# A change to a kernel

A Trainium2 kernel in Tile for eight cores. Each change is traced through the code before it is run; then its result is given, and at the end why.

## The inputs

From the reference program:

~~~python
kernel_name = 'mk_sandwich_d1_jaxref_r8_fd0450'
~~~

The reference program's inputs, by name, type and shape, before any split over the cores:

~~~text
L0_attn_hidden_states: bfloat16 [2, 512, 512]
L0_attn_in_proj_w: bfloat16 [18560, 512]
L0_attn_conv_w: bfloat16 [10240, 1, 4]
L0_attn_conv_b: bfloat16 [10240]
L0_attn_dt_bias: bfloat16 [128]
L0_attn_D: bfloat16 [128]
L0_attn_norm_w: bfloat16 [8192]
L0_attn_out_proj_w: bfloat16 [512, 8192]
L0_ffn_w1: bfloat16 [1376, 512]
L0_ffn_w3: bfloat16 [1376, 512]
L0_ffn_w2: bfloat16 [512, 1376]
L0_ffn_lora_A1: bfloat16 [16, 512]
L0_ffn_lora_B1: bfloat16 [1376, 16]
L0_ffn_lora_A3: bfloat16 [16, 512]
L0_ffn_lora_B3: bfloat16 [1376, 16]
L0_ffn_lora_A2: bfloat16 [16, 1376]
L0_ffn_lora_B2: bfloat16 [512, 16]
~~~

## The kernel

This version passes the check below.

~~~python
import concourse.bass as bass
from concourse import mybir
from concourse.kernels.custom_comms.mesh import tile_mesh_allgather_device, tile_mesh_alltoall_device
BF = mybir.dt.bfloat16
F32 = mybir.dt.float32
I32 = mybir.dt.int32
ALU = mybir.AluOpType
ACT = mybir.ActivationFunctionType
ALL8 = ("core_a", "core_b", "hbm")
GROUPS = [list(range(8))]
EPS = 1e-5
def input_shard_spec():
    return {
        "L0_attn_dt_bias": (ALL8,),
        "L0_attn_D": (ALL8,),
        "L0_attn_norm_w": (ALL8,),
        "L0_attn_out_proj_w": (None, ALL8),
    }
def kernel(tc, ins, outs):
    with tc.manual_schedule():
        body(tc, ins, outs)
def body(tc, ins, outs):
    nc = tc.nc
    V, S, G, PE, SP = nc.vector, nc.scalar, nc.gpsimd, nc.tensor, nc.sync
    hs = ins["L0_attn_hidden_states"].rearrange("b s d -> (b s) d")
    win = ins["L0_attn_in_proj_w"]
    convw = ins["L0_attn_conv_w"].rearrange("c o k -> c (o k)")
    convb = ins["L0_attn_conv_b"]
    wo = ins["L0_attn_out_proj_w"]
    w1, w3, w2 = ins["L0_ffn_w1"], ins["L0_ffn_w3"], ins["L0_ffn_w2"]
    out = outs[0].rearrange("b s d -> (b s) d")
    pid_sp = SP.partition_id()
    pid_g = G.partition_id()
    pid_v = V.partition_id()
    with tc.sbuf_pool(name="con", bufs=1) as con, tc.sbuf_pool(name="wk", bufs=2) as wk, \
            tc.psum_pool(name="ps", bufs=1) as ps:
        def bank(shape, dt=F32):
            return ps.tile(shape, dt, name="bk", tag="bk", bufs=8)
        def h2k(shape, dt=BF, name="h2"):
            return wk.tile(shape, dt, name=name, tag="h2", bufs=8)
        S.preload_act_table_set("natural_log_exp_and_others")
        xr = con.tile([128, 8, 512], BF, name="xr", tag="xr")
        hs_t = hs.rearrange("(t p) d -> p t d", p=128)
        for i in range(4):
            (SP if i < 2 else S).dma_start(out=xr[:, 2 * i:2 * i + 2, :], in_=hs_t[:, 2 * i:2 * i + 2, :])
        ident = con.tile([128, 128], BF, name="ident")
        tri = con.tile([128, 128], BF, name="tri")
        tri32 = con.tile([128, 128], F32, name="tri32")
        trigt = con.tile([128, 128], BF, name="trigt")
        ones32 = con.tile([128, 128], F32, name="ones32")
        iot = con.tile([128, 128], I32, name="iot")
        V.memset(ident[:], 1.0)
        V.memset(tri[:], 1.0)
        V.memset(trigt[:], 1.0)
        V.memset(ones32[:], 1.0)
        eps_t = con.tile([128, 1], F32, name="eps_t")
        V.memset(eps_t[:], EPS)
        nh = con.tile([128, 1], F32, name="nh")
        V.memset(nh[:], -0.5)
        G.affine_select(out=ident[:], in_=ident[:], pattern=[[-1, 128]], compare_op=ALU.is_equal, fill=0.0, base=0, channel_multiplier=1)
        G.affine_select(out=tri[:], in_=tri[:], pattern=[[1, 128]], compare_op=ALU.is_ge, fill=0.0, base=0, channel_multiplier=-1)
        G.affine_select(out=trigt[:], in_=trigt[:], pattern=[[-1, 128]], compare_op=ALU.is_ge, fill=0.0, base=-1, channel_multiplier=1)
        G.iota(iot[:], pattern=[[1, 128]], base=1, channel_multiplier=0)
        V.tensor_copy(tri32[:], tri[:])
        aneg = con.tile([128, 16], F32, name="aneg")
        V.tensor_scalar(aneg[:], iot[:, bass.ds(pid_v * 16, 16)], -1.0, None, op0=ALU.mult)
        wdt = con.tile([128, 4, 16], BF, name="wdt")
        wbc = con.tile([128, 2, 4, 128], BF, name="wbc")
        wx = con.tile([128, 2, 4, 512], BF, name="wx", tag="wx")
        wg = con.tile([128, 2, 4, 512], BF, name="wg", tag="wg")
        woT = con.tile([128, 8, 512], BF, name="woT")
        w1T = con.tile([128, 4, 1376], BF, name="w1T")
        w3T = con.tile([128, 4, 1376], BF, name="w3T")
        w2T = con.tile([128, 11, 512], BF, name="w2T")
        a1s = con.tile([128, 4, 16], BF, name="a1s")
        a3s = con.tile([128, 4, 16], BF, name="a3s")
        a2s = con.tile([128, 11, 16], BF, name="a2s")
        cw = con.tile([128, 10, 4], BF, name="cw")
        cb = con.tile([128, 10], BF, name="cb")
        dtb = con.tile([128, 16], BF, name="dtb")
        dd = con.tile([128, 16], BF, name="dd")
        nw = con.tile([128, 8], BF, name="nw")
        bcat = con.tile([128, 11, 32], BF, name="bcat")
        b2s = con.tile([128, 4, 16], BF, name="b2s")
        x_own = [con.tile([64, 512], BF, name="x_own%d" % b) for b in range(2)]
        TR = SP.dma_start_transpose
        with nc.allow_non_contiguous_dma(reason="small params"):
            G.dma_start(out=cw[:, 0:8, :], in_=convw[bass.ds(pid_g * 1024, 1024), :].rearrange("(c p) k -> p c k", p=128))
            G.dma_start(out=cw[:, 8, :], in_=convw[bass.ds(pid_g * 128 + 8192, 128), :])
            G.dma_start(out=cw[:, 9, :], in_=convw[bass.ds(pid_g * 128 + 9216, 128), :])
            G.dma_start(out=cb[:, 0:8], in_=convb[bass.ds(pid_g * 1024, 1024)].rearrange("(c p) -> p c", p=128))
            G.dma_start(out=cb[:, 8:9], in_=convb[bass.ds(pid_g * 128 + 8192, 128)].unsqueeze(1))
            G.dma_start(out=cb[:, 9:10], in_=convb[bass.ds(pid_g * 128 + 9216, 128)].unsqueeze(1))
            TR(out=wdt[:], in_=win[bass.ds(pid_sp * 16 + 18432, 16), :])
            SP.dma_start(out=dtb[:], in_=ins["L0_attn_dt_bias"][:].unsqueeze(0).to_broadcast([128, 16]))
            TR(out=wbc[:, 0], in_=win[bass.ds(pid_sp * 128 + 16384, 128), :])
            TR(out=wbc[:, 1], in_=win[bass.ds(pid_sp * 128 + 17408, 128), :])
            for i in range(2):
                TR(out=wx[:, i], in_=win[bass.ds(pid_sp * 1024 + 8192 + 512 * i, 512), :])
            for i in range(2):
                TR(out=wg[:, i], in_=win[bass.ds(pid_sp * 1024 + 512 * i, 512), :])
            SP.dma_start(out=dd[:], in_=ins["L0_attn_D"][:].unsqueeze(0).to_broadcast([128, 16]))
            SP.dma_start(out=nw[:], in_=ins["L0_attn_norm_w"].rearrange("(k p) -> p k", p=128))
            TR(out=woT[:], in_=wo[:])
            TR(out=w1T[:], in_=w1[:])
            TR(out=w3T[:], in_=w3[:])
            TR(out=w2T[:, 0:10, :], in_=w2[:, 0:1280])
            TR(out=w2T[:, 10:11, :], in_=w2[:, 1248:1376])
            TR(out=a1s[:], in_=ins["L0_ffn_lora_A1"][:])
            TR(out=a3s[:], in_=ins["L0_ffn_lora_A3"][:])
            TR(out=a2s[:, 0:10, :], in_=ins["L0_ffn_lora_A2"][:, 0:1280])
            TR(out=a2s[:, 10:11, :], in_=ins["L0_ffn_lora_A2"][:, 1248:1376])
            for o, nm in ((0, "L0_ffn_lora_B1"), (16, "L0_ffn_lora_B3")):
                SP.dma_start(out=bcat[:, 0:10, o:o + 16], in_=ins[nm][0:1280, :].rearrange("(j p) r -> p j r", p=128))
                SP.dma_start(out=bcat[:, 10, o:o + 16], in_=ins[nm][1248:1376, :])
            SP.dma_start(out=b2s[:], in_=ins["L0_ffn_lora_B2"].rearrange("(j p) r -> p j r", p=128))
            for b in range(2):
                for c in range(4):
                    SP.dma_start(out=x_own[b][16 * c:16 * c + 16, :], in_=hs[bass.ds(pid_sp * 16 + (b * 512 + c * 128), 16), :])
        hT = con.tile([128, 4, 1024], BF, name="hT")
        def ln_pair(i):
            mv = wk.tile([128, 2, 2], F32, name="mvp")
            for j in range(2):
                st = wk.tile([128, 6], F32, name="st")
                V.bn_stats(st[:], xr[:, 2 * i + j, :])
                V.bn_aggr(mv[:, j, :], st[:])
            rs = wk.tile([128, 2], F32, name="rsp")
            S.activation(rs[:], mv[:, :, 1], ACT.Ln, bias=eps_t[:])
            S.activation(rs[:], rs[:], ACT.Exp, scale=-0.5)
            for j in range(2):
                t = 2 * i + j
                xn = h2k([128, 512], name="xn")
                V.tensor_scalar(xn[:], xr[:, t, :], mv[:, j, 0:1], rs[:, j:j + 1], op0=ALU.subtract, op1=ALU.mult)
                pt = bank([128, 4, 128], BF)
                for k in range(4):
                    PE.transpose(pt[:, k, :], xn[:, k * 128:(k + 1) * 128], ident[:])
                S.copy(hT[:, :, t * 128:(t + 1) * 128], pt[:])
        dt = con.tile([128, 8, 16], F32, name="dt")
        dA = con.tile([128, 8, 16], F32, name="dA")
        ee = con.tile([128, 3, 8, 16], F32, name="ee")
        def dt_a(b):
            bs = slice(b * 4, b * 4 + 4)
            pdt = bank([128, 4, 16])
            for t in range(4):
                for k in range(4):
                    PE.matmul(pdt[:, t, :], lhsT=hT[:, k, (b * 4 + t) * 128:(b * 4 + t + 1) * 128], rhs=wdt[:, k, :], start=(k == 0), stop=(k == 3))
            z = wk.tile([128, 4, 16], F32, name="z")
            V.tensor_tensor(z[:], pdt[:], dtb[:].unsqueeze(1).to_broadcast([128, 4, 16]), op=ALU.add)
            az = wk.tile([128, 4, 16], F32, name="az")
            V.scalar_tensor_tensor(az[:], z[:], -1.0, z[:], op0=ALU.mult, op1=ALU.max)
            S.activation(az[:], az[:], ACT.Exp, scale=-1.0)
            S.activation(az[:], az[:], ACT.Ln, bias=1.0)
            V.scalar_tensor_tensor(dt[:, bs], z[:], 0.0, az[:], op0=ALU.max, op1=ALU.add)
            V.tensor_scalar(dt[:, bs], dt[:, bs], 0.001, 100.0, op0=ALU.max, op1=ALU.min)
            V.tensor_tensor(dA[:, bs], dt[:, bs], aneg[:].unsqueeze(1).to_broadcast([128, 4, 16]), op=ALU.mult)
        def dt_b(b):
            bs = slice(b * 4, b * 4 + 4)
            pcs = bank([128, 2, 64])
            dAf = dA[:, bs].rearrange("p t h -> p (t h)")
            PE.matmul(pcs[:, 0, :], lhsT=tri32[:], rhs=dAf, start=True, stop=True)
            PE.matmul(pcs[:, 1, :], lhsT=ones32[:], rhs=dAf, start=True, stop=True)
            cs = wk.tile([128, 2, 64], F32, name="cs")
            V.tensor_copy(cs[:], pcs[:])
            S.activation(ee[:, 0:2, bs], cs[:].rearrange("p a (t h) -> p a t h", h=16), ACT.Exp)
            dif = wk.tile([128, 4, 16], F32, name="dif")
            V.tensor_tensor(dif[:].rearrange("p t h -> p (t h)"), cs[:, 1, :], cs[:, 0, :], op=ALU.subtract)
            S.activation(ee[:, 2, bs], dif[:], ACT.Exp)
            V.tensor_tensor(ee[:, 2, bs], ee[:, 2, bs], dt[:, bs], op=ALU.mult)
        Rt, Lt = {}, {}
        def rmat(t, eng):
            for q in range(2):
                R = wk.tile([128, 8, 128], BF, name="R", bufs=3)
                Rt[t, q] = R
                if eng is V:
                    for h in range(8):
                        V.tensor_scalar(R[:, h, :], tri[:], dA[:, t, q * 8 + h:q * 8 + h + 1], None, op0=ALU.mult)
                else:
                    G.tensor_tensor(R[:], tri[:].unsqueeze(1).to_broadcast([128, 8, 128]),
                                    dA[:, t, q * 8:q * 8 + 8].unsqueeze(2).to_broadcast([128, 8, 128]), op=ALU.mult)
        def seg(t, q):
            if q == 0:
                Lt[t] = wk.tile([128, 16, 128], BF, name="L", bufs=5)
            pg = bank([128, 4, 128])
            PE.matmul(pg[:].rearrange("p h l -> p (h l)"), lhsT=trigt[:], rhs=Rt[t, q // 2][:, (q % 2) * 4:(q % 2) * 4 + 4, :], start=True, stop=True)
            S.activation(Lt[t][:, q * 4:q * 4 + 4, :], pg[:], ACT.Exp)
        acc = {}
        P4 = [con.tile([128, 516], BF, name="P%d" % i) for i in range(4)]
        pctr = [0]
        Pof = {}
        def proj(b, ct):
            pp = bank([128, 512])
            for k in range(4):
                w = wbc[:, ct - 8, k, :] if ct >= 8 else wx[:, ct // 4, k, (ct % 4) * 128:(ct % 4 + 1) * 128]
                PE.matmul(pp[:], lhsT=w, rhs=hT[:, k, b * 512:(b + 1) * 512], start=(k == 0), stop=(k == 3))
            P = P4[pctr[0] % 4]
            pctr[0] += 1
            S.copy(P[:, 4:516], pp[:])
            Pof[b, ct] = P
        def conv(b, ct):
            P = Pof[b, ct]
            if ct >= 8:
                if ct == 8:
                    acc[b, 'bc'] = wk.tile([128, 2, 512], BF, name="accbc", bufs=1)
                a = acc[b, 'bc'][:, ct - 8, :]
            else:
                acc[b, ct] = wk.tile([128, 512], BF, name="acc", bufs=9)
                a = acc[b, ct][:]
            V.tensor_scalar(a, P[:, 4:516], cwf[:, ct, 3:4], cbf[:, ct:ct + 1], op0=ALU.mult, op1=ALU.add)
            for k in range(3):
                tm = wk.tile([128, 512], BF, name="tm", bufs=2)
                V.tensor_scalar(tm[:], P[:, 1 + k:513 + k], cwf[:, ct, k:k + 1], None, op0=ALU.mult)
                V.tensor_tensor(a, a, tm[:], op=ALU.add)
        bcT, btok, xtok, sg = {}, {}, {}, {}
        def bc_silu(b):
            bcT[b] = wk.tile([128, 2, 512], BF, name="bcT")
            btok[b] = wk.tile([128, 4, 128], BF, name="btok")
            S.activation(bcT[b][:], acc[b, 'bc'][:], ACT.Silu)
            pt = bank([128, 4, 128], BF)
            for t in range(4):
                PE.transpose(pt[:, t, :], bcT[b][:, 0, t * 128:(t + 1) * 128], ident[:])
            V.tensor_copy(btok[b][:], pt[:])
        def xT(b, i):
            if i == 0:
                xtok[b] = con.tile([128, 4, 1024], BF, name="xtok%d" % b, tag=("xtok", "wx")[b])
            pt = bank([128, 4, 2, 128], BF)
            for j in range(2):
                for t in range(4):
                    PE.transpose(pt[:, t, j, :], acc[b, 2 * i + j][:, t * 128:(t + 1) * 128], ident[:])
            S.activation(xtok[b][:, :, i * 256:(i + 1) * 256], pt[:].rearrange("p t j c -> p t (j c)"), ACT.Silu)
        def gate(t, j):
            if j == 0:
                sg[t] = wk.tile([128, 1024], BF, name="sg", bufs=5)
            pp = bank([128, 512])
            for k in range(4):
                PE.matmul(pp[:], lhsT=hT[:, k, t * 128:(t + 1) * 128], rhs=wg[:, j, k, :], start=(k == 0), stop=(k == 3))
            S.activation(sg[t][:, j * 512:(j + 1) * 512], pp[:], ACT.Silu)
        DI = con.tile([128, 16, 128], BF, name="DI")
        def make_di():
            G.tensor_tensor(DI[:], ident[:].unsqueeze(1).to_broadcast([128, 16, 128]),
                            dd[:].unsqueeze(2).to_broadcast([128, 16, 128]), op=ALU.mult)
        xd, xw, tm2, prev, ygs, ygTs, sss = {}, {}, {}, {}, {}, {}, {}
        def s1(b, c):
            t = b * 4 + c
            tk = slice(c * 128, (c + 1) * 128)
            pcb = bank([128, 128])
            PE.matmul(pcb[:], lhsT=bcT[b][:, 0, tk], rhs=bcT[b][:, 1, tk], start=True, stop=True)
            cbm = wk.tile([128, 128], BF, name="cbm")
            V.tensor_tensor(cbm[:], pcb[:], tri[:], op=ALU.mult)
            V.tensor_tensor(Lt[t][:], Lt[t][:], cbm[:].unsqueeze(1).to_broadcast([128, 16, 128]), op=ALU.mult)
            xt = xtok[b][:, c, :].rearrange("p (h d) -> p h d", d=64)
            if c < 3:
                xw[t] = h2k([128, 16, 64], name="xw")
                G.tensor_tensor(xw[t][:], xt, ee[:, 2, t, :].unsqueeze(2).to_broadcast([128, 16, 64]), op=ALU.mult)
            xd[t] = h2k([128, 16, 64], name="xd")
            G.tensor_tensor(xd[t][:], xt, dt[:, t, :].unsqueeze(2).to_broadcast([128, 16, 64]), op=ALU.mult)
        def stt(b, c):
            t = b * 4 + c
            np_ = wk.tile([128, 1024], BF, name="prev", bufs=3)
            if c > 0:
                tm2 = h2k([128, 16, 64], name="tm2")
                G.tensor_tensor(tm2[:], prev[t - 1][:].rearrange("p (h d) -> p h d", d=64),
                                ee[:, 1, t, :].unsqueeze(2).to_broadcast([128, 16, 64]), op=ALU.mult)
                tm2f = tm2[:].rearrange("p h d -> p (h d)")
            xwf = xw[t][:].rearrange("p h d -> p (h d)")
            for j in range(2):
                sl = slice(j * 512, (j + 1) * 512)
                pst = bank([128, 512])
                PE.matmul(pst[:], lhsT=btok[b][:, c, :], rhs=xwf[:, sl], start=True, stop=True)
                if c == 0:
                    S.copy(np_[:, sl], pst[:])
                else:
                    V.tensor_tensor(np_[:, sl], pst[:], tm2f[:, sl], op=ALU.add)
            prev[t] = np_
        pys, pos = {}, {}
        def s2(b, c):
            t = b * 4 + c
            tk = slice(c * 128, (c + 1) * 128)
            for j in range(2):
                if c > 0:
                    po = bank([128, 512])
                    PE.matmul(po[:], lhsT=bcT[b][:, 1, tk], rhs=prev[t - 1][:, j * 512:(j + 1) * 512], start=True, stop=True)
                    pos[t, j] = po
            for j in range(2):
                py = bank([128, 512])
                for i in range(8):
                    h = j * 8 + i
                    o = py[:, i * 64:(i + 1) * 64]
                    PE.matmul(o, lhsT=DI[:, h, :], rhs=xtok[b][:, c, h * 64:(h + 1) * 64], start=True, stop=False)
                    PE.matmul(o, lhsT=Lt[t][:, h, :], rhs=xd[t][:, h, :], start=False, stop=True)
                pys[t, j] = py
        def s3(b, c):
            t = b * 4 + c
            yg = h2k([128, 1024], name="yg")
            ygs[t] = yg
            t1 = h2k([128, 16, 64], name="t1") if c > 0 else None
            for j in range(2):
                if c > 0:
                    V.tensor_tensor(t1[:, j * 8:j * 8 + 8, :], pos[t, j][:].rearrange("p (h d) -> p h d", d=64),
                                    ee[:, 0, t, j * 8:j * 8 + 8].unsqueeze(2).to_broadcast([128, 8, 64]), op=ALU.mult)
            for j in range(2):
                sl = slice(j * 512, (j + 1) * 512)
                if c > 0:
                    V.tensor_tensor(yg[:, sl], pys[t, j][:], t1[:, j * 8:j * 8 + 8, :].rearrange("p h d -> p (h d)"), op=ALU.add)
                else:
                    V.tensor_tensor(yg[:, sl], pys[t, j][:], sg[t][:, sl], op=ALU.mult)
            if c > 0:
                V.tensor_tensor(yg[:], yg[:], sg[t][:], op=ALU.mult)
        def s4(b, c):
            t = b * 4 + c
            yg = ygs[t]
            pt = bank([128, 8, 128], BF)
            for k in range(8):
                PE.transpose(pt[:, k, :], yg[:, k * 128:(k + 1) * 128], ident[:])
            sq = h2k([128, 1024], name="sq")
            ss = wk.tile([128, 1], F32, name="ss")
            S.activation(sq[:], yg[:], ACT.Square, accum_out=ss[:])
            ygT = h2k([128, 8, 128], name="ygT")
            ygTs[t] = ygT
            S.copy(ygT[:], pt[:])
            r1 = wk.tile([128, 1], F32, name="r1", bufs=3)
            sss[t] = r1
            V.tensor_scalar(r1[:], ss[:], 1.0 / 1024.0, EPS, op0=ALU.mult, op1=ALU.add)
            G.tensor_tensor(r1[:], r1[:], nh[:], op=ALU.pow)
        def s5(b, c):
            t = b * 4 + c
            pout = bank([128, 512])
            for k in range(8):
                PE.matmul(pout[:], lhsT=ygTs[t][:, k, :], rhs=woT[:, k, :], start=(k == 0), stop=(k == 7))
            part = wk.tile([128, 512], BF, name="part", bufs=2)
            S.activation(part[:], pout[:], ACT.Copy, scale=sss[t][:, 0:1])
            o = recv[64 * b + 16 * c:64 * b + 16 * c + 16]
            cc.remote_dma_broadcast_einops(o, part[:], remote_sem=cc.sems[b], rearrange="R (S p) f -> S p R f")
        aT = con.tile([128, 2, 4, 128], BF, name="aT")
        a2T = con.tile([128, 11, 128], BF, name="a2T")
        bT = con.tile([128, 1408], BF, name="bT")
        b2T = con.tile([128, 512], BF, name="b2T")
        def prep0():
            G.memset(aT[:], 0.0)
            G.memset(a2T[:], 0.0)
            G.memset(bT[:], 0.0)
            G.memset(b2T[:], 0.0)
        def prep1():
            for k in range(8):
                V.tensor_scalar(woT[:, k, :], woT[:, k, :], nwf[:, k:k + 1], None, op0=ALU.mult)
        def prep2():
            V.tensor_copy(aT[:, 0, :, 0:16], a1s[:])
            V.tensor_copy(aT[:, 1, :, 16:32], a3s[:])
            V.tensor_copy(a2T[:, :, 0:16], a2s[:])
            for j0 in range(0, 11, 6):
                n = min(6, 11 - j0)
                pt = bank([32, 6, 128], BF)
                for j in range(n):
                    PE.transpose(pt[:, j, :], bcat[:, j0 + j, :], ident[:])
                V.tensor_scalar(bT[0:32, j0 * 128:(j0 + n) * 128], pt[:, 0:n, :].rearrange("p j c -> p (j c)"), 2.0, None, op0=ALU.mult)
            pt = bank([16, 4, 128], BF)
            for j in range(4):
                PE.transpose(pt[:, j, :], b2s[:, j, :], ident[:])
            V.tensor_scalar(b2T[0:16, :], pt[:].rearrange("p j c -> p (j c)"), 2.0, None, op0=ALU.mult)
        F = {}
        def rstd_small(src):
            st = wk.tile([64, 6], F32, name="st6")
            V.bn_stats(st[:], src)
            mv = wk.tile([64, 2], F32, name="mv6")
            V.bn_aggr(mv[:], st[:])
            rs = wk.tile([64, 1], F32, name="rs6")
            V.tensor_scalar(rs[:], mv[:, 1:2], EPS, None, op0=ALU.add)
            G.tensor_tensor(rs[:], rs[:], nh[0:64], op=ALU.pow)
            return mv, rs
        def f0(b):
            cc.wait_inc(cc.sems[b], 64, acquire=[recv[64 * b:64 * b + 64]])
            po = bank([64, 512])
            for r in range(8):
                PE.matmul(po[:], lhsT=ident[64 * b:64 * b + 64, 64 * b:64 * b + 64], rhs=recv[64 * b:64 * b + 64, r, :], start=(r == 0), stop=(r == 7))
            mv, rs = rstd_small(po[:])
            x1 = wk.tile([64, 512], F32, name="x1")
            V.tensor_scalar(x1[:], po[:], mv[:, 0:1], rs[:, 0:1], op0=ALU.subtract, op1=ALU.mult)
            V.tensor_tensor(x1[:], x1[:], x_own[b][:], op=ALU.add)
            mv, rs = rstd_small(x1[:])
            hn = h2k([64, 512], name="hn")
            V.tensor_scalar(hn[:], x1[:], mv[:, 0:1], rs[:, 0:1], op0=ALU.subtract, op1=ALU.mult)
            F[b, 'x1'], F[b, 'hn'] = x1, hn
        def f1(b):
            pt = bank([128, 4, 64], BF)
            for k in range(4):
                PE.transpose(pt[:, k, :], F[b, 'hn'][:, k * 128:(k + 1) * 128], ident[0:64, 0:64])
            h2T = wk.tile([128, 4, 64], BF, name="h2T")
            V.tensor_copy(h2T[:], pt[:])
            pu = bank([128, 2, 64])
            for m in range(2):
                for k in range(4):
                    PE.matmul(pu[:, m, :], lhsT=aT[:, m, k, :], rhs=h2T[:, k, :], start=(k == 0), stop=(k == 3))
            u = wk.tile([128, 2, 64], BF, name="u")
            V.tensor_copy(u[:], pu[:])
            F[b, 'h2T'], F[b, 'u'] = h2T, u
        def f2(b, i):
            j0 = i * 4
            n = min(4, 11 - j0)
            h2T, u = F[b, 'h2T'], F[b, 'u']
            if i == 0:
                F[b, 'g'] = h2k([128, 11, 64], name="g")
            g = F[b, 'g']
            pf = bank([128, 2, 4, 64])
            for m, wT in ((0, w1T), (1, w3T)):
                for j in range(j0, j0 + n):
                    c0 = min(j * 128, 1248)
                    o = pf[:, m, j - j0, :]
                    for k in range(4):
                        PE.matmul(o, lhsT=wT[:, k, c0:c0 + 128], rhs=h2T[:, k, :], start=(k == 0), stop=False)
                    PE.matmul(o, lhsT=bT[:, j * 128:(j + 1) * 128], rhs=u[:, m, :], start=False, stop=True)
            sl = wk.tile([128, 4, 64], BF, name="sl")
            S.activation(sl[:, 0:n, :], pf[:, 0, 0:n, :], ACT.Silu)
            V.tensor_tensor(g[:, j0:j0 + n, :], pf[:, 1, 0:n, :], sl[:, 0:n, :], op=ALU.mult)
            if i == 2:
                V.memset(g[0:32, 10, :], 0.0)
        def f3(b):
            g = F[b, 'g']
            pf2 = bank([64, 512])
            for j in range(11):
                PE.matmul(pf2[:], lhsT=g[:, j, :], rhs=w2T[:, j, :], start=(j == 0), stop=False)
            pv = bank([128, 64])
            for j in range(11):
                PE.matmul(pv[:], lhsT=a2T[:, j, :], rhs=g[:, j, :], start=(j == 0), stop=(j == 10))
            vv = wk.tile([128, 64], BF, name="vv")
            V.tensor_copy(vv[:], pv[:])
            PE.matmul(pf2[:], lhsT=vv[:], rhs=b2T[:], start=False, stop=True)
            F[b, 'pf2'] = pf2
        def f4(b):
            pf2 = F[b, 'pf2']
            mv, rs = rstd_small(pf2[:])
            ln2 = h2k([64, 512], F32, name="ln2")
            V.tensor_scalar(ln2[:], pf2[:], mv[:, 0:1], rs[:, 0:1], op0=ALU.subtract, op1=ALU.mult)
            fin = h2k([64, 512], name="fin")
            V.tensor_tensor(fin[:], ln2[:], F[b, 'x1'][:], op=ALU.add)
            cc.remote_dma_broadcast_einops(every[64 * b:64 * b + 64], fin[:], remote_sem=cc.sems[2 + b], repeat="R p f -> S p R f")
        def f5(b):
            cc.wait_inc(cc.sems[2 + b], 16, acquire=[every[64 * b:64 * b + 64]])
            ov = out.rearrange("(b c r p) d -> b c p r d", b=2, c=4, r=8)
            for c in range(4):
                SP.dma_start(out=ov[b, c], in_=every[64 * b + 16 * c:64 * b + 16 * c + 16])
        cwf = con.tile([128, 10, 4], F32, name="cwf")
        cbf = con.tile([128, 10], F32, name="cbf")
        nwf = con.tile([128, 8], F32, name="nwf")
        for p_ in P4:
            V.memset(p_[:, 0:4], 0.0)
        ln_pair(0)
        ln_pair(1)
        V.tensor_copy(cwf[:], cw[:])
        V.tensor_copy(cbf[:], cb[:])
        dt_a(0)
        proj(0, 8)
        proj(0, 9)
        rmat(0, V)
        rmat(1, G)
        conv(0, 8)
        dt_b(0)
        proj(0, 0)
        conv(0, 9)
        seg(0, 0)
        seg(0, 1)
        ln_pair(2)
        seg(0, 2)
        seg(0, 3)
        proj(0, 1)
        rmat(2, G)
        conv(0, 0)
        ln_pair(3)
        proj(0, 2)
        conv(0, 1)
        for q in range(4):
            seg(1, q)
        dt_a(1)
        proj(0, 3)
        conv(0, 2)
        rmat(3, G)
        dt_b(1)
        proj(0, 4)
        conv(0, 3)
        for q in range(4):
            seg(2, q)
        proj(0, 5)
        conv(0, 4)
        proj(0, 6)
        conv(0, 5)
        for q in range(4):
            seg(3, q)
        proj(0, 7)
        prep0()
        make_di()
        bc_silu(0)
        gate(0, 0)
        xT(0, 0)
        gate(0, 1)
        conv(0, 6)
        xT(0, 1)
        gate(1, 0)
        conv(0, 7)
        xT(0, 2)
        gate(1, 1)
        gate(2, 0)
        xT(0, 3)
        gate(2, 1)
        gate(3, 0)
        gate(3, 1)
        recv = con.tile([128, 8, 512], BF, name="recv", tag="xr")
        every = con.tile([128, 8, 512], BF, name="every")
        with tc.collective(replica_groups=GROUPS, shared_outs=[recv[:], every[:]], sems=4) as cc:
            V.tensor_copy(nwf[:], nw[:])
            def A1(i):
                todo = [lambda: (rmat(4, G), proj(1, 8)), lambda: (conv(1, 8), proj(1, 9)), lambda: (conv(1, 9), [seg(4, q) for q in range(4)]),
                        lambda: (proj(1, 0), rmat(5, G)), lambda: (conv(1, 0), proj(1, 1)), lambda: (conv(1, 1), [seg(5, q) for q in range(4)]),
                        lambda: (proj(1, 2), rmat(6, G)), lambda: (conv(1, 2), proj(1, 3)), lambda: (conv(1, 3), [seg(6, q) for q in range(4)]),
                        lambda: (proj(1, 4), rmat(7, G)), lambda: (conv(1, 4), proj(1, 5)), lambda: (conv(1, 5), proj(1, 6)),
                        lambda: conv(1, 6), lambda: (proj(1, 7), conv(1, 7)), lambda: [seg(7, q) for q in range(4)],
                        lambda: (bc_silu(1), xT(1, 0)), lambda: gate(4, 0),
                        lambda: (xT(1, 1), gate(4, 1)), lambda: gate(5, 0), lambda: (xT(1, 2), gate(5, 1)),
                        lambda: gate(6, 0), lambda: (gate(6, 1), xT(1, 3)), lambda: (gate(7, 0), gate(7, 1))]
                if i < len(todo):
                    todo[i]()
            def B(b):
                yield s1(b, 0)
                yield s1(b, 1)
                yield stt(b, 0)
                yield s2(b, 0)
                yield s3(b, 0)
                yield s1(b, 2)
                yield stt(b, 1)
                yield s2(b, 1)
                yield s4(b, 0)
                yield s3(b, 1)
                yield s5(b, 0)
                yield s1(b, 3)
                yield stt(b, 2)
                yield s2(b, 2)
                yield s4(b, 1)
                yield s3(b, 2)
                yield s5(b, 1)
                yield s2(b, 3)
                yield s4(b, 2)
                yield s3(b, 3)
                yield s5(b, 2)
                yield s4(b, 3)
                yield s5(b, 3)
            for i, _ in enumerate(B(0)):
                A1(i)
                if i == 7:
                    prep1()
                if i == 12:
                    prep2()
            for i, _ in enumerate(B(1)):
                if i == 3:
                    f0(0)
                if i == 6:
                    f1(0)
                if i in (8, 10, 12):
                    f2(0, (i - 8) // 2)
                if i == 15:
                    f3(0)
                if i == 17:
                    f4(0)
                if i == 22:
                    f5(0)
            f0(1)
            f1(1)
            for i in range(3):
                f2(1, i)
            f3(1)
            f4(1)
            f5(1)
~~~

## The check

Each version is built for the chip and then run in the instruction-level simulator with its race detector on. The run must end, and the outputs must be finite and agree with the reference within bounds. A version can fail by a data race, a semaphore race, a deadlock, NaN or inf, wrong values, a read of memory that it has not written, or a refusal by the build. The simulator fills memory that was never written with NaN and refuses most reads of bytes that still belong to an earlier tile. Tile gives a tile its slot at its first write; tiles of one tag take their slots in the order in which the code first writes them, while other ready work may be reordered; a deadlock over slots is found when the kernel is built.

## Change 1, to the kernel above

~~~diff
--- before.py
+++ after.py
@@ -29,20 +29,19 @@
     wo = ins["L0_attn_out_proj_w"]
     w1, w3, w2 = ins["L0_ffn_w1"], ins["L0_ffn_w3"], ins["L0_ffn_w2"]
     out = outs[0].rearrange("b s d -> (b s) d")
-    pid_sp = SP.partition_id()
-    pid_g = G.partition_id()
-    pid_v = V.partition_id()
     with tc.sbuf_pool(name="con", bufs=1) as con, tc.sbuf_pool(name="wk", bufs=2) as wk, \
             tc.psum_pool(name="ps", bufs=1) as ps:
         def bank(shape, dt=F32):
             return ps.tile(shape, dt, name="bk", tag="bk", bufs=8)
         def h2k(shape, dt=BF, name="h2"):
             return wk.tile(shape, dt, name=name, tag="h2", bufs=8)
-        S.preload_act_table_set("natural_log_exp_and_others")
         xr = con.tile([128, 8, 512], BF, name="xr", tag="xr")
         hs_t = hs.rearrange("(t p) d -> p t d", p=128)
         for i in range(4):
-            (SP if i < 2 else S).dma_start(out=xr[:, 2 * i:2 * i + 2, :], in_=hs_t[:, 2 * i:2 * i + 2, :])
+            (SP if i % 2 == 0 else S).dma_start(out=xr[:, i, :], in_=hs_t[:, i, :])
+        pid_sp = SP.partition_id()
+        S.preload_act_table_set("natural_log_exp_and_others")
+        S.dma_start(out=xr[:, 4:8, :], in_=hs_t[:, 4:8, :])
         ident = con.tile([128, 128], BF, name="ident")
         tri = con.tile([128, 128], BF, name="tri")
         tri32 = con.tile([128, 128], F32, name="tri32")
@@ -62,6 +61,8 @@
         G.affine_select(out=trigt[:], in_=trigt[:], pattern=[[-1, 128]], compare_op=ALU.is_ge, fill=0.0, base=-1, channel_multiplier=1)
         G.iota(iot[:], pattern=[[1, 128]], base=1, channel_multiplier=0)
         V.tensor_copy(tri32[:], tri[:])
+        pid_g = G.partition_id()
+        pid_v = V.partition_id()
         aneg = con.tile([128, 16], F32, name="aneg")
         V.tensor_scalar(aneg[:], iot[:, bass.ds(pid_v * 16, 16)], -1.0, None, op0=ALU.mult)
         wdt = con.tile([128, 4, 16], BF, name="wdt")
@@ -183,53 +184,60 @@
             pg = bank([128, 4, 128])
             PE.matmul(pg[:].rearrange("p h l -> p (h l)"), lhsT=trigt[:], rhs=Rt[t, q // 2][:, (q % 2) * 4:(q % 2) * 4 + 4, :], start=True, stop=True)
             S.activation(Lt[t][:, q * 4:q * 4 + 4, :], pg[:], ACT.Exp)
-        acc = {}
-        P4 = [con.tile([128, 516], BF, name="P%d" % i) for i in range(4)]
+        NP = 8
+        Pb = [con.tile([128, 516], BF, name="P%d" % i) for i in range(NP)]
         pctr = [0]
-        Pof = {}
+        Pof, accbc, axs = {}, {}, {}
+        dg = con.tile([128, 8, 3, 128], BF, name="dg")
+        def make_dg():
+            for ct in range(8):
+                G.tensor_tensor(dg[:, ct], ident[:].unsqueeze(1).to_broadcast([128, 3, 128]),
+                                cw[:, ct, 0:3].unsqueeze(2).to_broadcast([128, 3, 128]), op=ALU.mult)
         def proj(b, ct):
             pp = bank([128, 512])
             for k in range(4):
                 w = wbc[:, ct - 8, k, :] if ct >= 8 else wx[:, ct // 4, k, (ct % 4) * 128:(ct % 4 + 1) * 128]
                 PE.matmul(pp[:], lhsT=w, rhs=hT[:, k, b * 512:(b + 1) * 512], start=(k == 0), stop=(k == 3))
-            P = P4[pctr[0] % 4]
+            P = Pb[pctr[0] % NP]
             pctr[0] += 1
             S.copy(P[:, 4:516], pp[:])
             Pof[b, ct] = P
-        def conv(b, ct):
+            if ct < 8:
+                a = wk.tile([128, 512], BF, name="ax", bufs=6)
+                V.tensor_scalar(a[:], P[:, 4:516], cwf[:, ct, 3:4], cbf[:, ct:ct + 1], op0=ALU.mult, op1=ALU.add)
+                axs[b, ct] = a
+        def convbc(b, ct):
             P = Pof[b, ct]
-            if ct >= 8:
-                if ct == 8:
-                    acc[b, 'bc'] = wk.tile([128, 2, 512], BF, name="accbc", bufs=1)
-                a = acc[b, 'bc'][:, ct - 8, :]
-            else:
-                acc[b, ct] = wk.tile([128, 512], BF, name="acc", bufs=9)
-                a = acc[b, ct][:]
+            if ct == 8:
+                accbc[b] = wk.tile([128, 2, 512], BF, name="accbc", bufs=1)
+            a = accbc[b][:, ct - 8, :]
             V.tensor_scalar(a, P[:, 4:516], cwf[:, ct, 3:4], cbf[:, ct:ct + 1], op0=ALU.mult, op1=ALU.add)
             for k in range(3):
-                tm = wk.tile([128, 512], BF, name="tm", bufs=2)
+                tm = wk.tile([128, 512], BF, name="tm", bufs=1)
                 V.tensor_scalar(tm[:], P[:, 1 + k:513 + k], cwf[:, ct, k:k + 1], None, op0=ALU.mult)
                 V.tensor_tensor(a, a, tm[:], op=ALU.add)
         bcT, btok, xtok, sg = {}, {}, {}, {}
         def bc_silu(b):
             bcT[b] = wk.tile([128, 2, 512], BF, name="bcT")
             btok[b] = wk.tile([128, 4, 128], BF, name="btok")
-            S.activation(bcT[b][:], acc[b, 'bc'][:], ACT.Silu)
+            S.activation(bcT[b][:], accbc[b][:], ACT.Silu)
             pt = bank([128, 4, 128], BF)
             for t in range(4):
                 PE.transpose(pt[:, t, :], bcT[b][:, 0, t * 128:(t + 1) * 128], ident[:])
             V.tensor_copy(btok[b][:], pt[:])
-        def xT(b, i):
-            if i == 0:
+        def xT(b, ct):
+            if ct == 0:
                 xtok[b] = con.tile([128, 4, 1024], BF, name="xtok%d" % b, tag=("xtok", "wx")[b])
-            pt = bank([128, 4, 2, 128], BF)
-            for j in range(2):
-                for t in range(4):
-                    PE.transpose(pt[:, t, j, :], acc[b, 2 * i + j][:, t * 128:(t + 1) * 128], ident[:])
-            S.activation(xtok[b][:, :, i * 256:(i + 1) * 256], pt[:].rearrange("p t j c -> p t (j c)"), ACT.Silu)
+            pt = bank([128, 4, 128])
+            P = Pof[b, ct]
+            for t in range(4):
+                for k in range(3):
+                    PE.matmul(pt[:, t, :], lhsT=P[:, 1 + k + t * 128:129 + k + t * 128], rhs=dg[:, ct, k, :], start=(k == 0), stop=False)
+                PE.matmul(pt[:, t, :], lhsT=axs[b, ct][:, t * 128:(t + 1) * 128], rhs=ident[:], start=False, stop=True)
+            S.activation(xtok[b][:, :, ct * 128:(ct + 1) * 128], pt[:], ACT.Silu)
         def gate(t, j):
             if j == 0:
-                sg[t] = wk.tile([128, 1024], BF, name="sg", bufs=5)
+                sg[t] = wk.tile([128, 1024], BF, name="sg", bufs=4)
             pp = bank([128, 512])
             for k in range(4):
                 PE.matmul(pp[:], lhsT=hT[:, k, t * 128:(t + 1) * 128], rhs=wg[:, j, k, :], start=(k == 0), stop=(k == 3))
@@ -331,12 +339,13 @@
             o = recv[64 * b + 16 * c:64 * b + 16 * c + 16]
             cc.remote_dma_broadcast_einops(o, part[:], remote_sem=cc.sems[b], rearrange="R (S p) f -> S p R f")
         aT = con.tile([128, 2, 4, 128], BF, name="aT")
-        a2T = con.tile([128, 11, 128], BF, name="a2T")
+        vvs = [con.tile([128, 64], BF, name="vv%d" % b) for b in range(2)]
         bT = con.tile([128, 1408], BF, name="bT")
         b2T = con.tile([128, 512], BF, name="b2T")
         def prep0():
             G.memset(aT[:], 0.0)
-            G.memset(a2T[:], 0.0)
+            for v_ in vvs:
+                G.memset(v_[:], 0.0)
             G.memset(bT[:], 0.0)
             G.memset(b2T[:], 0.0)
         def prep1():
@@ -345,7 +354,6 @@
         def prep2():
             V.tensor_copy(aT[:, 0, :, 0:16], a1s[:])
             V.tensor_copy(aT[:, 1, :, 16:32], a3s[:])
-            V.tensor_copy(a2T[:, :, 0:16], a2s[:])
             for j0 in range(0, 11, 6):
                 n = min(6, 11 - j0)
                 pt = bank([32, 6, 128], BF)
@@ -417,11 +425,11 @@
             pf2 = bank([64, 512])
             for j in range(11):
                 PE.matmul(pf2[:], lhsT=g[:, j, :], rhs=w2T[:, j, :], start=(j == 0), stop=False)
-            pv = bank([128, 64])
+            pv = bank([16, 64])
             for j in range(11):
-                PE.matmul(pv[:], lhsT=a2T[:, j, :], rhs=g[:, j, :], start=(j == 0), stop=(j == 10))
-            vv = wk.tile([128, 64], BF, name="vv")
-            V.tensor_copy(vv[:], pv[:])
+                PE.matmul(pv[:], lhsT=a2s[:, j, :], rhs=g[:, j, :], start=(j == 0), stop=(j == 10))
+            vv = vvs[b]
+            V.tensor_copy(vv[0:16, :], pv[:])
             PE.matmul(pf2[:], lhsT=vv[:], rhs=b2T[:], start=False, stop=True)
             F[b, 'pf2'] = pf2
         def f4(b):
@@ -440,80 +448,70 @@
         cwf = con.tile([128, 10, 4], F32, name="cwf")
         cbf = con.tile([128, 10], F32, name="cbf")
         nwf = con.tile([128, 8], F32, name="nwf")
-        for p_ in P4:
+        for p_ in Pb:
             V.memset(p_[:, 0:4], 0.0)
         ln_pair(0)
         ln_pair(1)
         V.tensor_copy(cwf[:], cw[:])
         V.tensor_copy(cbf[:], cb[:])
         dt_a(0)
+        make_dg()
         proj(0, 8)
         proj(0, 9)
         rmat(0, V)
-        rmat(1, G)
-        conv(0, 8)
-        dt_b(0)
         proj(0, 0)
-        conv(0, 9)
         seg(0, 0)
         seg(0, 1)
-        ln_pair(2)
+        proj(0, 1)
+        rmat(1, G)
         seg(0, 2)
         seg(0, 3)
-        proj(0, 1)
-        rmat(2, G)
-        conv(0, 0)
-        ln_pair(3)
+        convbc(0, 8)
+        ln_pair(2)
         proj(0, 2)
-        conv(0, 1)
+        convbc(0, 9)
+        dt_b(0)
         for q in range(4):
             seg(1, q)
+        ln_pair(3)
+        proj(0, 3)
+        rmat(2, V)
+        rmat(3, G)
         dt_a(1)
-        proj(0, 3)
-        conv(0, 2)
-        rmat(3, G)
-        dt_b(1)
         proj(0, 4)
-        conv(0, 3)
         for q in range(4):
             seg(2, q)
+        dt_b(1)
         proj(0, 5)
-        conv(0, 4)
-        proj(0, 6)
-        conv(0, 5)
         for q in range(4):
             seg(3, q)
+        prep0()
+        bc_silu(0)
+        xT(0, 0)
+        xT(0, 1)
+        proj(0, 6)
+        xT(0, 2)
         proj(0, 7)
-        prep0()
+        for i in range(3, 8):
+            xT(0, i)
         make_di()
-        bc_silu(0)
         gate(0, 0)
-        xT(0, 0)
         gate(0, 1)
-        conv(0, 6)
-        xT(0, 1)
         gate(1, 0)
-        conv(0, 7)
-        xT(0, 2)
         gate(1, 1)
-        gate(2, 0)
-        xT(0, 3)
-        gate(2, 1)
-        gate(3, 0)
-        gate(3, 1)
         recv = con.tile([128, 8, 512], BF, name="recv", tag="xr")
         every = con.tile([128, 8, 512], BF, name="every")
         with tc.collective(replica_groups=GROUPS, shared_outs=[recv[:], every[:]], sems=4) as cc:
             V.tensor_copy(nwf[:], nw[:])
             def A1(i):
-                todo = [lambda: (rmat(4, G), proj(1, 8)), lambda: (conv(1, 8), proj(1, 9)), lambda: (conv(1, 9), [seg(4, q) for q in range(4)]),
-                        lambda: (proj(1, 0), rmat(5, G)), lambda: (conv(1, 0), proj(1, 1)), lambda: (conv(1, 1), [seg(5, q) for q in range(4)]),
-                        lambda: (proj(1, 2), rmat(6, G)), lambda: (conv(1, 2), proj(1, 3)), lambda: (conv(1, 3), [seg(6, q) for q in range(4)]),
-                        lambda: (proj(1, 4), rmat(7, G)), lambda: (conv(1, 4), proj(1, 5)), lambda: (conv(1, 5), proj(1, 6)),
-                        lambda: conv(1, 6), lambda: (proj(1, 7), conv(1, 7)), lambda: [seg(7, q) for q in range(4)],
-                        lambda: (bc_silu(1), xT(1, 0)), lambda: gate(4, 0),
-                        lambda: (xT(1, 1), gate(4, 1)), lambda: gate(5, 0), lambda: (xT(1, 2), gate(5, 1)),
-                        lambda: gate(6, 0), lambda: (gate(6, 1), xT(1, 3)), lambda: (gate(7, 0), gate(7, 1))]
+                todo = [lambda: gate(2, 0), lambda: gate(2, 1), lambda: (gate(3, 0), rmat(4, G)), lambda: (gate(3, 1), proj(1, 8)),
+                        lambda: (convbc(1, 8), proj(1, 9)), lambda: (convbc(1, 9), [seg(4, q) for q in range(4)]),
+                        lambda: (rmat(5, G), proj(1, 0)), lambda: (proj(1, 1),), lambda: [seg(5, q) for q in range(4)],
+                        lambda: (proj(1, 2), rmat(6, G)), lambda: proj(1, 3), lambda: proj(1, 4),
+                        lambda: ([seg(6, q) for q in range(4)], rmat(7, G)), lambda: proj(1, 5), lambda: [seg(7, q) for q in range(4)],
+                        lambda: (bc_silu(1), proj(1, 6)), lambda: (proj(1, 7), xT(1, 0)),
+                        lambda: (xT(1, 1), xT(1, 2)), lambda: (xT(1, 3), xT(1, 4), xT(1, 5)), lambda: (xT(1, 6), xT(1, 7)),
+                        lambda: (gate(4, 0), gate(4, 1)), lambda: (gate(5, 0), gate(5, 1)), lambda: gate(6, 0), ]
                 if i < len(todo):
                     todo[i]()
             def B(b):
@@ -547,6 +545,8 @@
                 if i == 12:
                     prep2()
             for i, _ in enumerate(B(1)):
+                if i < 3:
+                    gate((6, 7, 7)[i], (1, 0, 1)[i])
                 if i == 3:
                     f0(0)
                 if i == 6:
~~~

### Trace

1. Hunks, in order.
   - Header: `pid_sp` moves after four one-tile loads of `xr`; the activation preload follows; `xr[:, 4:8, :]` goes on S; `pid_g` and `pid_v` move below `tri32`.
   - Conv: `P4` becomes `Pb` with eight tiles; new `dg` [128,8,3,128]; `proj` writes an `ax` tile (6 slots) for ct < 8; `convbc` keeps the vector path for ct 8 and 9 (`tm` 2 to 1).
   - `xT` becomes per-ct matmuls into a float32 bank; `sg` goes from 5 to 4 slots.
   - LoRA 2: `a2T` is dropped, `vvs` added, `pv` is [16,64], and `a2s` is the stationary operand.
   - The prologue, `A1` and the first three trips of `B(1)` are reordered.

2. Header. Are all eight tiles of `xr` loaded? The loop gives tiles 0 to 3 and the extra DMA gives 4 to 7, all disjoint. `pid_v` is set before `aneg` uses it; `pid_g` and `pid_sp` are set before the loads that index with them.

3. Convolution values. In `xT`, `lhsT=P[:, 1 + k + t * 128:129 + k + t * 128]` has 128 columns; at t=3, k=2 it ends at 515, inside 516. With `rhs=dg[:, ct, k, :]`, a diagonal, the product is P[c, token+1+k] times cw[c,k], already transposed to token by channel. The last matmul adds `axs` (tap 3 and bias) through `ident`. Columns 0:4 are zeroed by `for p_ in Pb`, and `S.copy` writes only 4:516, so each batch begins with zeros. The output slice `ct * 128` agrees with the channel order. These are the same four taps plus bias.

4. Accumulation. `pt` is 4×128 float32, exactly 2 KiB, one bank. Each t opens with `start=(k == 0)` and closes with the `ident` matmul before the next t opens. By the Trainium skill's PSUM page, `first_mm` clears the bank's bits but not its data, so t=1's start leaves t=0's finished columns intact. No group is open across another in that bank.

5. First writers. `cwf` and `cbf` are copied before `proj(0, 0)`. `dg` is written by `make_dg()` from `cw` (DMA) and `ident` before any `xT`; the operands are SBUF, legal for GpSimd. `Pof` and `axs` are set in `proj` before `xT` of that ct: `proj(0, 6)` precedes the loop reaching 6, and `proj(1, 7)` comes at trip 16 before `xT(1, 7)` at trip 19.

6. Reuse of `Pb`. Batch 0 takes P0, P1 for ct 8, 9; P2..P7 for ct 0..5; P0, P1 again for ct 6, 7, after both `convbc` calls. Batch 1 starts at counter 10: ct 8 in P2, 9 in P3, 0..3 in P4..P7, 4, 5 in P0, P1, and 6, 7 in P2, P3. All batch 0 `xT` calls are printed earlier, and `convbc(1, 8)`, `convbc(1, 9)` sit at trips 4 and 5, before trips 15 and 16. No live P is overwritten; Tile orders the read-then-write pairs.

7. Slots of `ax`. Batch 0 writes six, then `xT(0, 0)` and `xT(0, 1)` free two before `proj(0, 6)`. In batch 1, ct 0..5 fill all six by trip 13, and `proj(1, 6)` at trip 15 wants a seventh before `xT(1, 0)` at trip 16. Does this lock? The vector write of `ax(1,6)` waits for PE's `xT(1, 0)`. PE in between runs `proj(1, 6)`, `s5(0, 1)`, `proj(1, 7)`: their inputs are `hT`, `wx`, `woT` (V, trip 7), `ygTs[1]` (S, trip 14) and banks freed by S or by vector work printed before the block, `s3(0, 2)` at trip 15 included. None waits for the blocked instruction.
   `ax(1,7)` then waits for `xT(1, 1)` at trip 17, behind `s2(0, 3)`, which needs `prev[2]` (trip 12) and `Lt[3]` (trip 11), both done on V earlier. Its four banks leave four for `xT`, which S drains. The wait resolves.

8. `xtok[1]` shares tag `wx`. Its first write is S's Silu in `xT(1, 0)`; the last reader of `wx` is `proj(1, 7)`, printed just before it in trip 16. PE finishes that with no dependence on vector work behind the block.

9. Other tags.
   - `sg` with 4: sg4 at trip 20 needs `s3(0, 0)` at 4; sg5 at 21 needs trip 9; sg6 at 22 needs trip 15; sg7 at `B(1)` trip 1 needs trip 19. `s3(1, 3)` reads sg7 at trip 19 of `B(1)`.
   - `L` with 5: `seg(5)` at 8 needs `s2(0, 0)` at 3; `seg(6)` at 12 needs 7; `seg(7)` at 14 needs 13.
   - `R` with 3: `rmat(3, G)`'s second tile waits for `seg(2, 0)` and `seg(2, 1)`, which need V's `rmat(2)` tiles, PE and banks that S and V drain, not the waiting G work; later rmats follow the preceding seg calls.
   - `accbc(1)` at trip 4 follows `bc_silu(0)`. `tm` with one slot lives on V alone.
   - `todo` has 23 entries for 23 yields.

10. LoRA. `pv` takes 16 rows from `a2s[:, j, :]`, [128,16]. `vv[0:16, :]` is copied; rows 16..127 are zeroed by G in `prep0`, and `b2T` has zeros there too. The duplicated rows of j=10 stay masked by the memset of `g[0:32, 10, :]`.

11. Space, bytes per partition.
    - con: xr 8192, constants 2368, aneg/wdt/wbc 2240, wx/wg/woT 24576, w1T/w3T 22016, w2T 11264, small loads 1620, x_own 2048, hT 8192, dt/dA/ee 2560, Pb 8256, dg 6144, xtok0 8192, DI 4096, aT/vvs/bT/b2T 6144, casts 232, every 8192: 126332.
    - wk: h2 16384, R 6144, L 20480, accbc 2048, ax 6144, tm 1024, bcT 4096, btok 2048, sg 8192, prev 6144, x1 4096, part 2048, and 5820 for the rest: 84668.
    - The total is 211000 against about 208 KiB, about 212,800. Rounding small tiles and the P rows up to 32 bytes adds roughly 600. It fits with about 1.2 KB left, so the margin is thin.

12. Forecast. The riskiest new access is the seventh `ax` tile at `proj(1, 6)`; `xT(1, 0)` on PE, free of vector work behind the block, closes it. Values, zero pads and tile reuse hold. The residual doubt is the narrow SBUF margin. A pass is expected.

Verdict before the run: it passes the check (chance of passing: 80 in 100).

### Result

The version passed the check.

## Why change 1 passed

A near version deadlocked:

~~~text
concourse.bass_interp.DeadlockException: Deadlock detected!
Tile xtok1_1240 (needed by I-1258, InstActivation from kernel.py::237) is waiting for a slot of tag 'wx' of pool 'con' (bufs=1); all of that tag's slots are held by wx_141.
Tile bk_1336 (needed by I-1337, InstMatmult from kernel.py::296) is waiting for a slot of tag 'bk' (without tag= or offset=, a tile's tag is its name) of pool 'ps' (bufs=8); all of that tag's slots are held by bk_1241, bk_1259, bk_1277, bk_1289, bk_1297, bk_1315, bk_1317, bk_1319.
If the tiles on a line above must be live at the same time, raise bufs= for their tag or give some of them another tag.
[cut]
~~~

From that version to this one (the hunks that bear on the fault; 3 others are left out):

~~~diff
--- before.py
+++ after.py
@@ -185,5 +185,5 @@
             PE.matmul(pg[:].rearrange("p h l -> p (h l)"), lhsT=trigt[:], rhs=Rt[t, q // 2][:, (q % 2) * 4:(q % 2) * 4 + 4, :], start=True, stop=True)
             S.activation(Lt[t][:, q * 4:q * 4 + 4, :], pg[:], ACT.Exp)
-        NP = 6
+        NP = 8
         Pb = [con.tile([128, 516], BF, name="P%d" % i) for i in range(NP)]
         pctr = [0]
@@ -204,5 +204,5 @@
             Pof[b, ct] = P
             if ct < 8:
-                a = wk.tile([128, 512], BF, name="ax", bufs=NP)
+                a = wk.tile([128, 512], BF, name="ax", bufs=6)
                 V.tensor_scalar(a[:], P[:, 4:516], cwf[:, ct, 3:4], cbf[:, ct:ct + 1], op0=ALU.mult, op1=ALU.add)
                 axs[b, ct] = a
@@ -510,6 +510,6 @@
                         lambda: (proj(1, 2), rmat(6, G)), lambda: proj(1, 3), lambda: proj(1, 4),
                         lambda: ([seg(6, q) for q in range(4)], rmat(7, G)), lambda: proj(1, 5), lambda: [seg(7, q) for q in range(4)],
-                        lambda: (bc_silu(1), xT(1, 0), xT(1, 1)), lambda: (proj(1, 6), xT(1, 2)),
-                        lambda: (proj(1, 7), xT(1, 3)), lambda: (xT(1, 4), xT(1, 5)), lambda: (xT(1, 6), xT(1, 7)),
+                        lambda: (bc_silu(1), proj(1, 6)), lambda: (proj(1, 7), xT(1, 0)),
+                        lambda: (xT(1, 1), xT(1, 2)), lambda: (xT(1, 3), xT(1, 4), xT(1, 5)), lambda: (xT(1, 6), xT(1, 7)),
                         lambda: (gate(4, 0), gate(4, 1)), lambda: (gate(5, 0), gate(5, 1)), lambda: gate(6, 0), ]
                 if i < len(todo):
~~~

The easiest place to break is tag `wx`, which has one slot: `xtok1` takes it over from the weight tile, so the first write of `xtok1`, the Silu in `xT(1, 0)`, can be placed only after the last `proj` of batch 1 that reads `wx`.

In this version `lambda: (bc_silu(1), proj(1, 6)), lambda: (proj(1, 7), xT(1, 0))` puts `proj(1, 7)`, the last reader, before that Silu.

The near version had `lambda: (bc_silu(1), xT(1, 0), xT(1, 1)), lambda: (proj(1, 6), xT(1, 2))` and `lambda: (proj(1, 7), xT(1, 3))`. There `xtok1_1240` waits for `wx_141`, which `proj(1, 6)` and `proj(1, 7)` read only later in the code. The S work that would drain the banks of `xT(1, 0)`, `xT(1, 1)`, `s5(0, 1)`, `proj(1, 6)` and `xT(1, 2)` is the waiting Silu or stands behind it, and the next three banks go to `s2(0, 3)`. Its second `py`, `bk_1336`, then finds all eight held, so PE never reaches `proj(1, 7)`, the reader that still keeps `wx_141`. That is the message's pair of lines.

Moving the projections first also lets P buffers and `ax` slots be wanted before batch 1's `xT` frees any. With `NP = 8`, ct 6 and 7 of batch 1 land in P2 and P3, last used by `convbc(1, 8)` and `convbc(1, 9)`. The seventh `ax` waits for `xT(1, 0)` on PE, which depends on no vector work behind it.

On a chip. No chip run of this version is shown, and a pass in the simulator leaves that open.

The trace in hindsight. The forecast was right. Step 8 decided it: "printed just before it in trip 16" names the order the near version lacked. Step 7 closed the slot wait that this order creates.

Step 11 holds, but its entry "constants 2368" already counts `eps_t` and `nh` at 32 bytes each, while the other entries are not rounded. Unrounded, `ident`, `tri` and `trigt` take 768 bytes, `tri32`, `ones32` and `iot` 1536, `eps_t` and `nh` 8, in all 2312; the con sum is then 126276 and the total 210944. Rounding every tile up to 32 bytes adds 672 to that and gives 211616, still under about 212,800. The build settles the doubt about space.

To carry over. When a tile takes over a single-slot tag from a weight tile, check that every reader of the weights is written before the new tile's first write, then recheck the buffers that the earlier readers now need sooner.
